# A change to a kernel

A Trainium2 kernel in raw Bass. Each change is traced through the code before it is run; then its result is given, and at the end why.

## The inputs

From the reference program:

~~~python
kernel_name = 'mk_adj_resnorm_d2_adj_r2_df4b3c'
_drawn_inputs = setup_inputs
def setup_inputs(seed: int=0):
    np.random.seed(seed)
    _w = jnp.asarray
    def _rec_inputs():
        import jax
        import jax.numpy as jnp
        _gk = jax.random.key(seed)
        x = -0.0002928 + 1 * jax.random.normal(jax.random.fold_in(_gk, 1), (4096, 256), jnp.float32)
        _a = jax.random.bernoulli(jax.random.fold_in(_gk, 2), 0.00195312, (4096, 4096))
        adj = _a.astype(jnp.int32)
        return (x, adj)
    x, adj = _rec_inputs()
    def _L0_gnn_setup():
        import jax, jax.numpy as jnp
        import numpy as np
        EPS = 1e-08
        key = jax.random.key(seed)
        k1, k2, k3 = jax.random.split(key, 3)
        N, IN_DIM, OUT_DIM = (4096, 256, 256)
        h = jax.random.normal(k1, (N, IN_DIM), dtype=jnp.float32)
        adj = jax.random.randint(k2, (N, N), 0, 2, dtype=jnp.int32)
        W = jax.random.normal(k3, (OUT_DIM, IN_DIM), dtype=jnp.float32) * (1.0 / np.sqrt(IN_DIM))
        return {'h': h, 'adj': adj, 'W': W}
    _L0_gnn_all = _L0_gnn_setup()
    _L0_gnn_in = {k: v for k, v in _L0_gnn_all.items() if k in ('W',)}
    del _L0_gnn_all
    def _L1_gnn_setup():
        import jax, jax.numpy as jnp
        import numpy as np
        N, D_IN, D_OUT = (4096, 256, 256)
        key = jax.random.key(seed)
        ks = jax.random.split(key, 8)
        scale_in = 1.0 / np.sqrt(D_IN)
        scale_cat = 1.0 / np.sqrt(2 * D_OUT)
        return {'x': jax.random.normal(ks[0], (N, D_IN), dtype=jnp.float32), 'adj': jax.random.randint(ks[1], (N, N), 0, 2, dtype=jnp.int32), 'W_self': jax.random.uniform(ks[2], (D_IN, D_OUT), jnp.float32, -scale_in, scale_in), 'b_self': jax.random.uniform(ks[3], (D_OUT,), jnp.float32, -scale_in, scale_in), 'W_nb': jax.random.uniform(ks[4], (D_IN, D_OUT), jnp.float32, -scale_in, scale_in), 'b_nb': jax.random.uniform(ks[5], (D_OUT,), jnp.float32, -scale_in, scale_in), 'W_comb': jax.random.uniform(ks[6], (2 * D_OUT, D_OUT), jnp.float32, -scale_cat, scale_cat), 'b_comb': jax.random.uniform(ks[7], (D_OUT,), jnp.float32, -scale_cat, scale_cat)}
    _L1_gnn_all = _L1_gnn_setup()
    _L1_gnn_in = {k: v for k, v in _L1_gnn_all.items() if k in ('W_self', 'b_self', 'W_nb', 'b_nb', 'W_comb', 'b_comb')}
    del _L1_gnn_all
    return {'x': x, 'adj': adj, 'L0_gnn_W': _L0_gnn_in['W'], 'L1_gnn_W_self': _L1_gnn_in['W_self'], 'L1_gnn_b_self': _L1_gnn_in['b_self'], 'L1_gnn_W_nb': _L1_gnn_in['W_nb'], 'L1_gnn_b_nb': _L1_gnn_in['b_nb'], 'L1_gnn_W_comb': _L1_gnn_in['W_comb'], 'L1_gnn_b_comb': _L1_gnn_in['b_comb']}
def setup_inputs(seed=0):
    import zlib
    import numpy as np
    out = dict(_drawn_inputs(seed))
    spreads = {}
    factors = {'L1_gnn_b_self': 6.224, 'L1_gnn_b_nb': 5.27, 'L1_gnn_b_comb': 3.169}
    for name, (base, spread) in spreads.items():
        noise = np.random.default_rng([zlib.crc32(name.encode()), seed]).standard_normal(out[name].shape)
        drawn = base * np.exp(spread * noise) if base else spread * noise
        out[name] = jnp.asarray(drawn.astype(out[name].dtype))
    for name, factor in factors.items():
        out[name] = (out[name] * factor).astype(out[name].dtype)
    return out
~~~

## The kernel

This version passes the check below. Parts that the changes do not touch are left out, as marked.

~~~python
import concourse.bass as bass
from concourse import mybir
from contextlib import ExitStack
import math
N, D, P = 4096, 256, 128
KD = D // P
NT = N // P
SUB = 4
SW = SUB * P
NS = N // SW
BITS = 8
NC = NT // BITS
UNITS = BITS // 2
UPS = NC * UNITS
QUARTER = N // 4
VW = 2 * D + 2
LOW = D + 2
EPS_SIM = 1e-8
EPS_LN = 1e-5
SIM_SCALE = 1024.0
VAL_TOP = 8192.0
X1_SCALE = 2048.0
MASK_ONE = 2.0
EXP_BIAS = -1.0 + 13.0 * math.log(2.0)
def gnn_kernel(nc, x, adj, w0, w_self, b_self, w_nb, b_nb, w_comb, b_comb, out):
    f32, f16, bf16 = mybir.dt.float32, mybir.dt.float16, mybir.dt.bfloat16
    u16, u8, i32 = mybir.dt.uint16, mybir.dt.uint8, mybir.dt.int32
    ALU, ACT, AX = mybir.AluOpType, mybir.ActivationFunctionType, mybir.AxisListType
    ds = bass.ds
    ctx = ExitStack()
    with ctx:
        def sb(name, shape, dt):
            return ctx.enter_context(nc.sbuf_tensor(name, shape, dt))
        def sem(name):
            return ctx.enter_context(nc.semaphore(name))
        X = sb("X", [P, NT, D], f32)
# ... lines 37 to 43 left out
        exps_split = sb("exps_split", [P, 2, 2, SUB, 2, P], f16)
# ... lines 45 to 81 left out
        bcomb_in = wst[:, 6, :]
        bcast = wstT[:, 6:8, :].rearrange("p a (b n) -> p (a b) n", n=P)
        mask_flat = mask[:, :, :].rearrange("p b w -> p (b w)")
        xT = mask_flat[:, 0:4 * SW].bitcast(f32).rearrange("p (t k n) -> p t k n", t=SUB, k=KD)
        unit = mask_flat[:, 4 * SW:8 * SW].bitcast(f16).rearrange("p (h t d) -> p h t d", h=2, t=SUB)
        mask16 = mask_flat.bitcast(f16).rearrange("p (b w) -> p b w", w=SW)
        mask_pairs = mask_flat.bitcast(f16).rearrange("p (q w) -> p q w", w=2 * SW)
        x1s = values
        Xc = X[:, :, :].rearrange("p (b c) d -> p c b d", c=NC)
        x1c = x1s[:, :, :].rearrange("p (b c) d -> p c b d", c=NC)
        late = similar[:, :, :, :].rearrange("p h k n -> p (h k n)").bitcast(f32)
        aggT = late[:, 0:1024].rearrange("p (k n) -> p k n", k=KD)
        x1T = late[:, 1024:2048].rearrange("p (t k n) -> p t k n", t=SUB, k=KD)
        feat = late[:, 2048:3072].rearrange("p (t d) -> p t d", d=D)
        result = late[:, 3072:4096].rearrange("p (t d) -> p t d", d=D)
        ps = ctx.enter_context(nc.psum_tensor("ps", [P, 8, 512], f32))
        ps_flat = ps[:, :, :].rearrange("p b w -> p (b w)")
        sim_ps = [ps_flat[:, 0:1024], ps_flat[:, 1024:2048]]
        word_ps = sim_ps[1].bitcast(bf16)
        out_ps = ps[:, 4:8, :]
        kept = nc.dram_tensor("kept_exps", (NS, NC, NS, P, SUB, 2, P), f16, kind="Internal").ap()
        x_first, x_rest, w_in, wc_in = sem("x_first"), sem("x_rest"), sem("w_in"), sem("wc_in")
        w0_ready = sem("w0_ready")
        consts, staged, ln_done = sem("consts"), sem("staged"), sem("layernorm_done")
        pool_step = sem("pool_step")
        w_t, w_tc = sem("w_transposed"), sem("w_copied")
        bc_done, fused, fused_copied = sem("bias_columns"), sem("weights_fused"), sem("fused_copied")
        xt_done, xt_copied = sem("x_transposed"), sem("x_copied")
        wh_done, wh_copied, sq_done = sem("wh_done"), sem("wh_copied"), sem("squares_done")
        n2_done, rn_done = sem("norm2_done"), sem("rnorm_done")
        unit_hi, unit_done = sem("unit_high"), sem("unit_done")
        ut_done, ut_copied = sem("unit_transposed"), sem("unit_copied")
        top_done, max_done, all_max, scale_done, vscale_done = (
            sem("row_max_done"), sem("max_done"), sem("all_max"), sem("scale_done"), sem("vscale_done"))
        vh_done, vl_done = sem("values_high"), sem("values_low")
        adj_ready = [sem("adj_ready0"), sem("adj_ready1")]
        bits_done, deg_done = sem("bits_done"), sem("deg_done")
        pairs_done, sums_done = sem("pairs_done"), sem("sums_done")
        kept_done = {b: sem(f"kept_done{b}") for b in range(1, NS)}
        mirror_ready = {b: sem(f"mirror_ready{b}") for b in range(NS - 1)}
        words_t, words_stored = sem("words_transposed"), sem("words_stored")
        unpacked, diag_done = sem("unpacked"), sem("diag_done")
        sims, exps, highs, lows, masked, attended = (
            sem("sims"), sem("exps"), sem("highs"), sem("lows"), sem("masked"), sem("attended"))
        rs_done, rs_scaled, attn_read = sem("rsum_done"), sem("rsum_scaled"), sem("attn_read")
        st_done, parts_done, var_done, rstd_done = (
            sem("stats_done"), sem("moment_parts"), sem("variance_done"), sem("rstd_done"))
        deg_sum, deg_max, rdeg_done = sem("deg_sum"), sem("deg_max"), sem("rdeg_done")
        x1_hi, x1_split = sem("x1_high"), sem("x1_split")
        mask_ready, mask_used = sem("mask_ready"), sem("mask_used")
        agg_copied = sem("agg_copied")
        x1t_done, x1t_copied = sem("x1_transposed"), sem("x1t_copied")
        feat_done, feat_b, feat_sum, feat_res = (
            sem("features_done"), sem("features_biased"), sem("features_summed"), sem("features_residual"))
        stored = sem("stored")
        block = ctx.enter_context(nc.Block())
        def since(eng, s, v):
            if not (isinstance(v, int) and v <= 0):
                eng.wait_ge(s, v)
        def pair_of(k):
            return UNITS - 1 - k % UNITS
        def computed(s, k):
            return [kk for kk in range(2) if 2 * pair_of(k) + kk >= s]
        def mirrored(s, k):
            return [kk for kk in range(2) if 2 * pair_of(k) + kk < s]
        def units_computed(s):
            return sum(1 for k in range(UNITS) if computed(s, k))
        def computed_before(s, c, k):
            return NC * sum(units_computed(i) for i in range(s)) + units_computed(s) * c + k
        VALUE_ORDER = [0] + list(range(NS - 1, 0, -1))
        def value_groups(k):
            return [(at, g) for at, g in enumerate(VALUE_ORDER)
                    if (g // 2 == pair_of(k) if g else k == 0)]
        def values_split(k):
            return sum(len(value_groups(i)) for i in range(k + 1))
        def unit_at(s, c, k):
            return UPS * s + UNITS * c + k
        def quarter(tile, r):
            return 4 * tile + r + 1
        @block.sync
        def _(sp):
            xv = x.rearrange("(t p) d -> p t d", p=P)
            sp.dma_start(stage[:, :, :], xv[:, 0:SUB, :]).then_inc(staged, 16)
            sp.dma_start(X[:, 0:2 * SUB, :], xv[:, 0:2 * SUB, :]).then_inc(x_first, 16)
            def load_adj(tile, r):
                sp.dma_start(adj_in[:, r % 2, :],
                             adj[ds(tile * P, P), r * QUARTER:(r + 1) * QUARTER]).then_inc(adj_ready[r % 2], 16)
            def next_adj(tile, r):
                sp.wait_ge(bits_done, quarter(tile, r))
                load_adj(tile if r < 2 else tile + 1, (r + 2) % 4)
            def stage_x(g):
                since(sp, xt_done, g)
                sp.dma_start(stage[:, :, :], X[:, ds(g * SUB, SUB), :]).then_inc(staged, 16)
            sp.wait_ge(x_first, 16)
            stage_x(1)
            sp.dma_start(X[:, 2 * SUB:NT, :], xv[:, 2 * SUB:NT, :]).then_inc(x_rest, 16)
            load_adj(0, 0)
            load_adj(0, 1)
            sp.wait_ge(x_rest, 16)
            with sp.Fori(2, NS - SUB + 1) as g:
                stage_x(g)
            with sp.Fori(0, SUB - 1) as t:
                stage_x(t + (NS - SUB + 1))
                for r in range(4):
                    next_adj(t, r)
            for r in range(4):
                next_adj(SUB - 1, r)
            def load_mirror(s, c, k):
                for kk in mirrored(s, k):
                    b = 2 * pair_of(k) + kk
                    since(sp, sims, unit_at(s, c, k) - 1)
                    sp.wait_ge(kept_done[s], 16 * NC * s)
                    sp.dma_start(mirror_in[:, k % 2, kk, :, :, :],
                                 kept[b, ds(c, 1), s, :, :, :, :].rearrange("o p t h n -> (o p) t h n")).then_inc(
                                     mirror_ready[b], 16)
            def keep_exps(s, c, k):
                for kk in computed(s, k):
                    b = 2 * pair_of(k) + kk
                    if b > s:
                        sp.wait_ge(lows, computed_before(s, c, k) + 1)
                        sp.dma_start(kept[s, :, b, :, ds(c, 1), :, :].rearrange("t p o h n -> p t (o h n)"),
                                     exps_split[:, k % 2, kk, :, :, :].rearrange("p t h n -> p t (h n)")).then_inc(
                                         kept_done[b], 16)
            def traffic(s, c):
                end = isinstance(c, int) and c == NC - 1
                for k in range(UNITS):
                    if k + 2 < UNITS:
                        load_mirror(s, c, k + 2)
                    elif not end:
                        load_mirror(s, c + 1, k - 2)
                    elif s + 1 < NS:
                        load_mirror(s + 1, 0, k - 2)
                    if s + 1 < NS and not (s + 2 == NS and end and k >= 2):
                        next_adj(SUB * (s + 1) + c, k)
                    keep_exps(s, c, k)
            for s in range(NS):
                with sp.Fori(0, NC - 1) as c:
                    traffic(s, c)
                traffic(s, NC - 1)
            def stage_x1(s):
                sp.dma_start(stage[:, :, :], X[:, ds(s * SUB, SUB), :]).then_inc(staged, 16)
            def store(s):
                sp.wait_ge(ln_done, NS + s + 1)
                sp.dma_start(out[ds(s * SW, SW), :].rearrange("(t p) d -> p t d", p=P),
                             result).then_inc(stored, 16)
            sp.wait_ge(ln_done, NS)
            stage_x1(0)
            with sp.Fori(1, NS) as s:
                sp.wait_ge(x1t_done, s)
                stage_x1(s)
# ... lines 232 to 235 left out
        def _(pool):
# ... lines 237 to 245 left out
            last.then_inc(consts, 1)
            with pool.Fori(0, NS) as g:
                pool.wait_ge(n2_done, g + 1)
                nc.gpsimd.tensor_tensor(out=rnorm[:], in0=rnorm[:], in1=minus_half[:], op=ALU.pow).then_inc(rn_done, 1)
            pool.wait_ge(max_done, 1)
            nc.gpsimd.partition_all_reduce(big[:, 1:2], big[:, 0:1], P, bass.bass_isa.ReduceOp.max).then_inc(all_max, 1)
            pool.wait_ge(all_max, 1)
            nc.gpsimd.tensor_tensor(out=big[:, 2:3], in0=big[:, 1:2], in1=minus_half[:, 0:1], op=ALU.pow)
            nc.gpsimd.tensor_tensor(out=big[:, 3:4], in0=big[:, 1:2], in1=plus_half[:], op=ALU.pow).then_inc(
                scale_done, 1)
            with pool.Fori(0, 2 * NS) as at:
                pool.wait_ge(var_done, at + 1)
                nc.gpsimd.tensor_tensor(out=rstd[:], in0=rstd[:], in1=minus_half[:], op=ALU.pow).then_inc(
                    rstd_done, 1)
        @block.tensor
        def _(pe):
            def transpose_weights(bank, w):
                for ko in range(KD):
                    for ki in range(KD):
                        last = nc.tensor.transpose(ps[:, bank, ki * D + ko * P:ki * D + (ko + 1) * P],
                                                   w[:, ko, ki * P:(ki + 1) * P], ident32[:])
                last.then_inc(w_t, 1)
# ... lines 268 to 270 left out
            def transpose_x(g):
                since(pe, xt_copied, g)
                pe.wait_ge(staged, 16 * g + 16)
                for t in range(SUB):
                    for k in range(KD):
                        at = (t * KD + k) * P
                        last = nc.tensor.transpose(ps_flat[:, at:at + P],
                                                   stage[:, t, k * P:(k + 1) * P], ident32[:])
                last.then_inc(xt_done, 1)
            def project(g):
                pe.wait_ge(xt_copied, g + 1)
                pe.wait_ge(w_tc, 1)
                since(pe, wh_copied, g)
                for t in range(SUB):
                    for k in range(KD):
                        last = nc.tensor.matmul(ps_flat[:, 1024 + t * D:1024 + (t + 1) * D], xT[:, t, k, :],
                                                w0T[:, k, :], start=(k == 0), stop=(k == KD - 1))
                last.then_inc(wh_done, 1)
            def transpose_unit(g):
                pe.wait_ge(unit_done, g + 1)
                since(pe, ut_copied, g)
                dst = ps_flat[:, 3072:4096].bitcast(f16)
                for h in range(2):
                    for k in range(KD):
                        for t in range(SUB):
                            at = (h * KD + k) * SW + t * P
                            last = nc.tensor.transpose(dst[:, at:at + P], unit[:, h, t, k * P:(k + 1) * P],
                                                       ident16[:])
                last.then_inc(ut_done, 1)
            transpose_x(0)
            transpose_x(1)
            project(0)
            with pe.Fori(1, NS - 1) as g:
                transpose_x(g + 1)
                project(g)
# ... lines 306 to 326 left out
            def similarities(s, c, k):
                n = unit_at(s, c, k)
                since(pe, masked, n - 1)
                for kk in mirrored(s, k):
                    b = 2 * pair_of(k) + kk
                    pe.wait_ge(mirror_ready[b], 16 * (NC * (s - b - 1) + c + 1))
                    dst = sim_ps[k % 2][:, kk * SW:(kk + 1) * SW].bitcast(f16)
                    for h in range(2):
                        for t in range(SUB):
                            at = h * SW + t * P
                            last = nc.tensor.transpose(dst[:, at:at + P], mirror_in[:, k % 2, kk, t, h, :], ident16[:])
                for kk in computed(s, k):
                    jb = NC * (2 * pair_of(k) + kk) + c
                    terms = [(hj, hi, d) for hj, hi in ((0, 0), (0, 1), (1, 0)) for d in range(KD)]
                    for i, (hj, hi, d) in enumerate(terms):
                        last = nc.tensor.matmul(sim_ps[k % 2][:, kk * SW:(kk + 1) * SW],
                                                similar[:, hj, d, ds(jb * P, P)],
                                                similar[:, hi, d, s * SW:(s + 1) * SW],
                                                start=(i == 0), stop=(i == len(terms) - 1))
                last.then_inc(sims, 1)
            def attend(s, c, k):
                n = unit_at(s, c, k)
                first = isinstance(c, int) and c == 0 and k == 0
                end = isinstance(c, int) and c == NC - 1 and k == UNITS - 1
                pe.wait_ge(masked, n + 1)
                if s == 0 and isinstance(c, int) and c == 0:
                    pe.wait_ge(vl_done, values_split(k))
                if first:
                    since(pe, attn_read, s)
                for kk in range(2):
                    jb = NC * (2 * pair_of(k) + kk) + c
                    row = values[:, ds(jb, 1), :].rearrange("p o w -> p (o w)")
                    for t in range(SUB):
                        hi = Ph[:, k, kk, t * P:(t + 1) * P]
                        lo = Pl[:, k, kk, t * P:(t + 1) * P]
                        nc.tensor.matmul(out_ps[:, t, 0:D + 1], hi, row[:, 0:D + 1],
                                         start=first and kk == 0, stop=False, skip_group_check=True)
                        nc.tensor.matmul(out_ps[:, t, 0:D], hi, row[:, LOW:LOW + D],
                                         start=False, stop=False, skip_group_check=True)
                        last = nc.tensor.matmul(out_ps[:, t, 0:D + 1], lo, row[:, 0:D + 1],
                                                start=False, stop=end and kk == 1, skip_group_check=True)
                last.then_inc(attended, 1)
            def transpose_words(s):
                pe.wait_ge(sums_done, 3 * SUB * (s + 1))
                since(pe, masked, UPS * s)
                for t in range(SUB):
                    for c in range(NC):
                        last = nc.tensor.transpose(word_ps[:, c * SW + t * P:c * SW + (t + 1) * P],
                                                   row_words[:, t, c * P:(c + 1) * P], identb[:])
                last.then_inc(words_t, 1)
            def attention_tile(s, begin):
                if begin:
                    pe.wait_ge(ut_copied, NS)
                else:
                    attend(s - 1, NC - 1, UNITS - 2)
                similarities(s, 0, 0)
                if begin:
                    pe.wait_ge(fused_copied, 2)
                transpose_words(s)
                if not begin:
                    attend(s - 1, NC - 1, UNITS - 1)
                pe.wait_ge(words_stored, 2 * s + 2)
                similarities(s, 0, 1)
                for q in range(2, UNITS):
                    similarities(s, 0, q)
                    attend(s, 0, q - 2)
                with pe.Fori(1, NC) as c:
                    for q in range(UNITS):
                        similarities(s, c, q)
                        attend(s, c - 1 if q < 2 else c, (q - 2) % UNITS)
            for s in range(NS):
                attention_tile(s, s == 0)
            for k in (UNITS - 2, UNITS - 1):
                attend(NS - 1, NC - 1, k)
            def aggregate(s, c, begin):
                first = isinstance(c, int) and c == 0
                end = isinstance(c, int) and c == NC - 1
                if begin:
                    pe.wait_ge(x1_split, 1 if first else c + 2)
                for b in range(BITS):
                    pe.wait_ge(mask_ready, BITS * (NC * s + c) + b + 1)
                    if begin and first and b == BITS - 1:
                        pe.wait_ge(x1_split, 2)
                    for k in range(KD):
                        for h in range(2):
                            jb = NC * b + c
                            at = (LOW if h else 0) + k * P
                            last = nc.tensor.matmul(ps[:, k, :],
                                                    x1s[:, ds(jb, 1), at:at + P].rearrange("p o n -> p (o n)"),
                                                    mask16[:, b, :],
                                                    start=first and b == 0 and h == 0,
                                                    stop=end and b == BITS - 1 and h == 1, skip_group_check=True)
                    last.then_inc(mask_used, 1)
            def transpose_x1(s):
                since(pe, x1t_copied, s)
                pe.wait_ge(staged, 16 * (NS + s + 1))
                for t in range(SUB):
                    for k in range(KD):
                        at = 1024 + (t * KD + k) * P
                        last = nc.tensor.transpose(
                            ps_flat[:, at:at + P],
                            stage[:, t, k * P:(k + 1) * P], ident32[:])
                last.then_inc(x1t_done, 1)
            def features(s):
                pe.wait_ge(x1t_copied, s + 1)
                pe.wait_ge(agg_copied, 2 * s + 2)
                since(pe, feat_sum, s)
                for t in range(SUB):
                    for k in range(KD):
                        nc.tensor.matmul(ps[:, 4 + t, 0:D], x1T[:, t, k, :], M1[:, k, :],
                                         start=(k == 0), stop=(k == KD - 1))
                    for k in range(KD):
                        last = nc.tensor.matmul(ps[:, 4 + t, D:2 * D], aggT[:, k, t * P:(t + 1) * P], M2[:, k, :],
                                                start=(k == 0), stop=(k == KD - 1))
                last.then_inc(feat_done, 1)
            def layer_tile(s, begin):
                if not begin:
                    pe.wait_ge(agg_copied, 2 * s)
                aggregate(s, 0, begin)
                if not begin:
                    features(s - 1)
                with pe.Fori(1, NC - 1) as c:
                    aggregate(s, c, begin)
                aggregate(s, NC - 1, begin)
                transpose_x1(s)
            layer_tile(0, True)
            with pe.Fori(1, NS) as s:
                layer_tile(s, False)
            features(NS - 1)
        @block.scalar
        def _(act):
            def rows(w):
                return w.rearrange("(k p) d -> p k d", p=P)
            act.dma_start(w0_in, rows(w0)).then_inc(w0_ready, 16)
            for dst, w in ((wself_in, w_self), (wnb_in, w_nb)):
                act.dma_start(dst, rows(w)).then_inc(w_in, 16)
            act.dma_start(wcomb_in, rows(w_comb)).then_inc(wc_in, 16)
            for i, b in enumerate((b_self, b_nb)):
                for k in range(KD):
                    act.dma_start(bcol[:, KD * i + k:KD * i + k + 1],
                                  b[k * P:(k + 1) * P].rearrange("(p o) -> p o", o=1)).then_inc(wc_in, 16)
            act.dma_start(bcomb_in, b_comb.rearrange("(o d) -> o d", o=1).broadcast_to([P, D])).then_inc(wc_in, 16)
            def keep_wh(g):
                act.wait_ge(wh_done, g + 1)
                wh = Wh[:, ds(g * SUB, SUB), :]
                nc.scalar.copy(wh, ps_flat[:, 1024:2048].rearrange("p (t d) -> p t d", d=D)).then_inc(wh_copied, 1)
                act.wait_ge(wh_copied, g + 1)
                for t in range(SUB):
                    last = nc.scalar.activation(sign_junk[:, t * D:(t + 1) * D],
                                                Wh[:, ds(g * SUB + t, 1), :].rearrange("p o d -> p (o d)"),
                                                ACT.Square, accum_out=norm2[:, ds(g * SUB + t, 1)])
                last.then_inc(sq_done, 1)
            def keep_unit(g):
                act.wait_ge(ut_done, g + 1)
                nc.scalar.copy(similar[:, :, :, ds(g * SW, SW)].rearrange("p h k n -> p (h k) n"),
                               ps_flat[:, 3072:4096].bitcast(f16).rearrange("p (a n) -> p a n", a=2 * KD)).then_inc(
                                   ut_copied, 1)
            def count_degree(tile, r, squared=None):
                act.wait_ge(bits_done, quarter(tile, r))
                act.wait_ge(sq_done, NS if squared is None else squared)
                since(act, deg_done, quarter(tile, r) - 1)
                nc.scalar.activation(sign_junk[:], bits[:, r % 2, :], ACT.Sign,
                                     accum_out=degree[:, ds(tile, 1), r:r + 1].rearrange("p o h -> p (o h)")
                                     ).then_inc(deg_done, 1)
            keep_wh(0)
            with act.Fori(1, NS - SUB - 1) as g:
                keep_wh(g)
                keep_unit(g - 1)
            with act.Fori(NS - SUB - 1, NS - 1) as g:
                keep_wh(g)
                keep_unit(g - 1)
                for r in range(4):
                    count_degree(g - (NS - SUB - 1), r, g + 1)
            keep_wh(NS - 1)
            keep_unit(NS - 2)
            for i, wT in enumerate((wselfT, wnbT)):
                act.wait_ge(w_t, 2 + i)
                nc.scalar.copy(wT, ps[:, 4 + i, :].rearrange("p (k d) -> p k d", k=KD)).then_inc(w_tc, 1)
            act.wait_ge(fused, 1)
            nc.scalar.copy(M1[:, :, :], ps[:, 4, :].rearrange("p (k d) -> p k d", k=KD))
            nc.scalar.copy(M2[:, :, :], ps[:, 5, :].rearrange("p (k d) -> p k d", k=KD)).then_inc(fused_copied, 1)
            keep_unit(NS - 1)
            def high_values(k):
                for _, g in value_groups(k):
                    nc.scalar.activation(values[:, g * SUB:(g + 1) * SUB, 0:D], Wh[:, g * SUB:(g + 1) * SUB, :],
                                         ACT.Copy, scale=big[:, 2:3]).then_inc(vh_done, 1)
            act.wait_ge(vscale_done, 1)
            high_values(0)
            def unit_exps(s, c, k):
                kks = computed(s, k)
                if not kks:
                    return
                f = computed_before(s, c, k)
                z = sim_ps[k % 2][:, kks[0] * SW:2 * SW]
                act.wait_ge(sims, unit_at(s, c, k) + 1)
                nc.scalar.activation(z, z, ACT.Exp, bias=exp_bias[:], scale=1.0 / SIM_SCALE ** 2).then_inc(exps, 1)
                act.wait_ge(exps, f + 1)
                since(act, masked, unit_at(s, c, k) - 1)
                for sp_, cp in (((s, c),) if k >= 2 else ((s, c - 1),)):
                    if isinstance(cp, int) and cp < 0:
                        sp_, cp = s - 1, NC - 1
                    if sp_ >= 0:
                        for kk in computed(sp_, k + 2):
                            b = 2 * pair_of(k + 2) + kk
                            if b > sp_:
                                act.wait_ge(kept_done[b], 16 * (NC * sp_ + cp + 1))
                nc.scalar.copy(exps_split[:, k % 2, kks[0]:2, :, 0, :].rearrange("p k t n -> p (k t) n"),
                               z.rearrange("p (t n) -> p t n", n=P)).then_inc(highs, 1)
            def iteration(s, c, begin):
                for k in range(UNITS):
                    if begin and k == 0:
                        act.wait_ge(words_t, s + 1)
                        act.wait_ge(vl_done, NS if s else 1)
                        nc.scalar.copy(words[:, s, 0, :], word_ps[:, 0:SW]).then_inc(words_stored, 1)
                    unit_exps(s, c, k)
                    if begin and k == 0:
                        nc.scalar.copy(words[:, s, 1:NC, :].rearrange("p c w -> p (c w)"),
                                       word_ps[:, SW:NC * SW]).then_inc(words_stored, 1)
                    if begin and s == 0 and k + 1 < UNITS:
                        high_values(k + 1)
                    if s + 1 < NS:
                        count_degree(SUB * (s + 1) + c, k)
            for s in range(NS):
                iteration(s, 0, True)
                with act.Fori(1, NC) as c:
                    iteration(s, c, False)
            def high_x1(c, b0, b1):
                nc.scalar.mul(x1c[:, c, b0:b1, 0:D], Xc[:, c, b0:b1, :], X1_SCALE).then_inc(x1_hi, 1)
            act.wait_ge(attended, UPS * NS)
            act.wait_ge(ln_done, NS - 1)
            high_x1(0, 0, BITS - 1)
            act.wait_ge(ln_done, NS)
            high_x1(0, BITS - 1, BITS)
            for c in range(1, NC):
                high_x1(c, 0, BITS)
            with act.Fori(0, NS) as s:
                act.wait_ge(mask_used, BITS * NC * (s + 1))
                since(act, feat_done, s)
                nc.scalar.mul(aggT[:, 0, :], ps[:, 0, :], 1.0 / (MASK_ONE * X1_SCALE)).then_inc(agg_copied, 1)
                act.wait_ge(x1t_done, s + 1)
                nc.scalar.copy(x1T, ps_flat[:, 1024:2048].rearrange("p (t k n) -> p t k n", t=SUB, k=KD)).then_inc(
                    x1t_copied, 1)
        @block.vector
        def _(dve):
            dve.wait_ge(w_t, 1)
            nc.vector.tensor_copy(w0T, ps[:, 4, :].rearrange("p (k d) -> p k d", k=KD)).then_inc(w_tc, 1)
            nc.vector.memset(values[:, :, D:D + 2], 1.0)
            def copy_xt(g):
                dve.wait_ge(xt_done, g + 1)
                since(dve, wh_done, g)
                nc.vector.tensor_copy(xT, ps_flat[:, 0:1024].rearrange("p (t k n) -> p t k n", t=SUB, k=KD)).then_inc(
                    xt_copied, 1)
            def guard_norms(g):
                dve.wait_ge(sq_done, g + 1)
                since(dve, unit_done, g)
                nc.vector.tensor_scalar(rnorm[:], norm2[:, ds(g * SUB, SUB)], EPS_SIM, 1.0 / SIM_SCALE ** 2,
                                        ALU.add, ALU.mult).then_inc(n2_done, 1)
            def split_units(g):
                dve.wait_ge(rn_done, g + 1)
                since(dve, ut_done, g)
                for t in range(SUB):
                    row = Wh[:, ds(g * SUB + t, 1), :].rearrange("p o d -> p (o d)")
                    last = nc.vector.tensor_scalar(unit[:, 0, t, :], row, rnorm[:, t:t + 1], None, ALU.mult)
                last.then_inc(unit_hi, 1)
                dve.wait_ge(unit_hi, g + 1)
                for t in range(SUB):
                    row = Wh[:, ds(g * SUB + t, 1), :].rearrange("p o d -> p (o d)")
                    last = nc.vector.scalar_tensor_tensor(unit[:, 1, t, :], row, rnorm[:, t:t + 1],
                                                          unit[:, 0, t, :], ALU.mult, ALU.subtract)
                last.then_inc(unit_done, 1)
            def pack(tile, r):
                m = quarter(tile, r)
                dve.wait_ge(adj_ready[r % 2], 16 * (2 * tile + r // 2) + 16)
                since(dve, deg_done, m - 2)
                since(dve, pairs_done, m - 2)
                for i in range(2):
                    last = nc.vector.tensor_scalar(bits[:, r % 2, i * SW:(i + 1) * SW],
                                                   adj_in[:, r % 2, i * SW:(i + 1) * SW],
                                                   0, float(2 ** (2 * r + i)), ALU.is_gt, ALU.mult)
                last.then_inc(bits_done, 1)
                dve.wait_ge(bits_done, m)
                since(dve, sums_done, 3 * tile + r - 1)
                nc.vector.tensor_tensor(out=pair[:, r % 2, :], in0=bits[:, r % 2, 0:SW],
                                        in1=bits[:, r % 2, SW:2 * SW], op=ALU.add).then_inc(pairs_done, 1)
                dve.wait_ge(pairs_done, m)
            def add_pair(s, t, r):
                tile = SUB * s + t
                if r == 0:
                    return
                if r == 1:
                    since(dve, words_t, s)
                row = row_words[:, ds(t, 1), :].rearrange("p o w -> p (o w)")
                if r > 1:
                    dve.wait_ge(sums_done, 3 * tile + r - 1)
                nc.vector.tensor_tensor(out=row, in0=pair[:, 0, :] if r == 1 else row, in1=pair[:, r % 2, :],
                                        op=ALU.add).then_inc(sums_done, 1)
            copy_xt(0)
# ... lines 624 to 627 left out
            last.then_inc(bc_done, 1)
            with dve.Fori(0, NS - SUB - 1) as g:
                copy_xt(g + 1)
                guard_norms(g)
                split_units(g)
            def group_and_words(g):
                copy_xt(g + 1)
                for r in range(4):
                    pack(g - (NS - SUB - 1), r)
                    add_pair(0, g - (NS - SUB - 1), r)
                    if r == 1:
                        guard_norms(g)
                split_units(g)
            group_and_words(NS - SUB - 1)
            with dve.Fori(NS - SUB, NS - 1) as g:
                group_and_words(g)
            guard_norms(NS - 1)
            dve.wait_ge(sq_done, NS)
            nc.vector.tensor_reduce(out=big[:, 0:1], in_=norm2[:], op=ALU.max, axis=AX.X).then_inc(top_done, 1)
            dve.wait_ge(top_done, 1)
            nc.vector.tensor_scalar(big[:, 0:1], big[:, 0:1], EPS_SIM, None, ALU.add).then_inc(max_done, 1)
            split_units(NS - 1)
            dve.wait_ge(fused, 1)
            nc.vector.tensor_tensor(out=bias[:], in0=ps[:, 3, 0:D], in1=bcomb_in, op=ALU.add).then_inc(
                fused_copied, 1)
            dve.wait_ge(scale_done, 1)
            nc.vector.tensor_scalar(big[:, 2:3], big[:, 2:3], VAL_TOP, None, ALU.mult)
            nc.vector.tensor_scalar(big[:, 3:4], big[:, 3:4], 1.0 / VAL_TOP, None, ALU.mult).then_inc(vscale_done, 1)
            dve.wait_ge(vscale_done, 1)
            def low_values(k):
                for at, g in value_groups(k):
                    dve.wait_ge(vh_done, at + 1)
                    nc.vector.scalar_tensor_tensor(values[:, g * SUB:(g + 1) * SUB, LOW:LOW + D],
                                                   Wh[:, g * SUB:(g + 1) * SUB, :], big[:, 2:3],
                                                   values[:, g * SUB:(g + 1) * SUB, 0:D],
                                                   ALU.mult, ALU.subtract).then_inc(vl_done, 1)
            low_values(0)
            def unpack(s, c, k):
                n = unit_at(s, c, k)
                since(dve, masked, n - (UNITS - 1))
                w = words[:, s, ds(c, 1), :].rearrange("p a w -> p (a w)")
                for b in (2 * pair_of(k), 2 * pair_of(k) + 1):
                    last = nc.vector.tensor_scalar(mask[:, b, :], w, 14 - b, 0x4000,
                                                   ALU.logical_shift_left, ALU.bitwise_and)
                last.then_inc(unpacked, 1)
                if s // 2 == pair_of(k):
                    dve.wait_ge(unpacked, n + 1)
                    own = mask16[:, s, ds(c * P, P)]
                    nc.vector.tensor_tensor(out=own, in0=own, in1=diag2[:], op=ALU.max).then_inc(diag_done, 1)
            def unit_low(s, c, k):
                kks = computed(s, k)
                if not kks:
                    return
                dve.wait_ge(highs, computed_before(s, c, k) + 1)
                split = exps_split[:, k % 2, kks[0]:2, :, :, :].rearrange("p k t h n -> p (k t) h n")
                z = sim_ps[k % 2][:, kks[0] * SW:2 * SW].rearrange("p (t n) -> p t n", n=P)
                nc.vector.tensor_tensor(out=split[:, :, 1, :], in0=z, in1=split[:, :, 0, :],
                                        op=ALU.subtract).then_inc(lows, 1)
            def unit_mask(s, c, k):
                n = unit_at(s, c, k)
                dve.wait_ge(unpacked, n + 1)
                if s // 2 == pair_of(k):
                    dve.wait_ge(diag_done, NC * s + c + 1)
                since(dve, attended, n - (UNITS - 1))
                if mirrored(s, k):
                    dve.wait_ge(sims, n + 1)
                for kk in mirrored(s, k):
                    exps_t = sim_ps[k % 2][:, kk * SW:(kk + 1) * SW].bitcast(f16)
                    for h, dst in enumerate((Ph, Pl)):
                        last = nc.vector.tensor_tensor(out=dst[:, k, kk, :], in0=exps_t[:, h * SW:(h + 1) * SW],
                                                       in1=mask16[:, 2 * pair_of(k) + kk, :], op=ALU.mult)
                kks = computed(s, k)
                if kks:
                    dve.wait_ge(lows, computed_before(s, c, k) + 1)
                    b = 2 * pair_of(k)
                    m = mask16[:, b + kks[0]:b + 2, :].rearrange("p k (t n) -> p (k t) n", n=P)
                    split = exps_split[:, k % 2, kks[0]:2, :, :, :].rearrange("p k t h n -> p (k t) h n")
# ... lines 705 to 709 left out
            def read_attention(s):
# ... lines 711 to 714 left out
                dve.wait_ge(rs_done, s + 1)
                nc.vector.tensor_scalar(rsum[:], rsum[:], big[:, 3:4], None, ALU.mult).then_inc(rs_scaled, 1)
                dve.wait_ge(rs_scaled, s + 1)
                for t in range(SUB):
# ... lines 719 to 722 left out
            def moments_of(tiles, at):
# ... lines 724 to 733 left out
                dve.wait_ge(parts_done, 2 * at + 1)
                nc.vector.tensor_scalar(mean[:], mean_sum[:], 0.5, None, ALU.mult)
                nc.vector.tensor_tensor(out=gap2[:], in0=mean_gap[:], in1=mean_gap[:], op=ALU.mult)
                nc.vector.tensor_scalar(squares[:], squares[:], 1.0 / D, EPS_LN, ALU.mult, ALU.add).then_inc(
# ... lines 738 to 741 left out
            def normalise(dst, tiles, at):
                dve.wait_ge(rstd_done, at + 1)
                for t in range(SUB):
                    last = nc.vector.tensor_scalar(dst(t), tiles(t), mean[:, t:t + 1], rstd[:, t:t + 1],
                                                   ALU.subtract, ALU.mult)
                last.then_inc(ln_done, 1)
            def x_tile(s):
                return lambda t: X[:, ds(SUB * s + t, 1), :].rearrange("p o d -> p (o d)")
            def mixed_tile(t):
                return mixed[:, t, :]
            def iteration(s, c, finish):
                for k in range(UNITS):
                    if finish and k == 0:
                        dve.wait_ge(words_stored, 2 * s + 1)
                    elif finish and k == 1:
                        dve.wait_ge(words_stored, 2 * s + 2)
                    unpack(s, c, k)
                    unit_low(s, c, k)
                    unit_mask(s, c, k)
                    if finish and s > 0 and k == 0:
                        read_attention(s - 1)
                    if s + 1 < NS:
                        pack(SUB * (s + 1) + c, k)
                        add_pair(s + 1, c, k)
                    if finish and s > 0 and k == 1:
                        dve.wait_ge(attn_read, s)
                        moments_of(mixed_tile, s - 1)
                    if finish and s > 0 and k == 3:
                        normalise(x_tile(s - 1), mixed_tile, s - 1)
                    if finish and s == 0 and k + 1 < UNITS:
                        low_values(k + 1)
            for s in range(NS):
                iteration(s, 0, True)
                with dve.Fori(1, NC) as c:
                    iteration(s, c, False)
            def unpack_late(s, c, begin):
                w = words[:, ds(s, 1), ds(c, 1), :].rearrange("p o a w -> p (o a w)")
                for b in range(BITS):
                    if not begin:
                        dve.wait_ge(mask_used, BITS * (NC * s + c - 1) + b + 1)
                    nc.vector.tensor_scalar(mask[:, b, :], w, 14 - b, 0x4000,
                                            ALU.logical_shift_left, ALU.bitwise_and).then_inc(mask_ready, 1)
            dve.wait_ge(deg_done, 4 * NT)
            nc.vector.tensor_reduce(out=rdeg[:], in_=degree[:], op=ALU.add, axis=AX.X).then_inc(deg_sum, 1)
            dve.wait_ge(deg_sum, 1)
            nc.vector.tensor_scalar(rdeg[:], rdeg[:], 1.0, None, ALU.max).then_inc(deg_max, 1)
            dve.wait_ge(deg_max, 1)
            nc.vector.reciprocal(rdeg[:], rdeg[:]).then_inc(rdeg_done, 1)
            dve.wait_ge(masked, UPS * NS)
            unpack_late(0, 0, True)
            def low_x1(c, b0, b1, at):
                dve.wait_ge(x1_hi, at)
                nc.vector.scalar_tensor_tensor(x1c[:, c, b0:b1, LOW:LOW + D], Xc[:, c, b0:b1, :], X1_SCALE,
                                               x1c[:, c, b0:b1, 0:D], ALU.mult, ALU.subtract).then_inc(x1_split, 1)
# ... lines 796 to 804 left out
            def keep_aggregate(s):
                dve.wait_ge(mask_used, BITS * NC * (s + 1))
                since(dve, feat_done, s)
                nc.vector.tensor_scalar(aggT[:, 1, :], ps[:, 1, :], 1.0 / (MASK_ONE * X1_SCALE), None,
                                        ALU.mult).then_inc(agg_copied, 1)
            def sum_features(s):
# ... lines 811 to 822 left out
                nc.vector.scalar_tensor_tensor(feat, feat, 0.0, X[:, ds(SUB * s, SUB), :],
                                               ALU.max, ALU.add).then_inc(feat_res, 1)
            def finish_features(s):
                dve.wait_ge(feat_res, s + 1)
                moments_of(lambda t: feat[:, t, :], NS + s)
                since(dve, stored, 16 * s)
                normalise(lambda t: result[:, t, :], lambda t: feat[:, t, :], NS + s)
            def layer_tile(s, begin):
                if not begin:
                    unpack_late(s, 0, False)
                unpack_late(s, 1, False)
                if not begin:
                    sum_features(s - 1)
                unpack_late(s, 2, False)
                if not begin:
                    finish_features(s - 1)
                unpack_late(s, 3, False)
                keep_aggregate(s)
            layer_tile(0, True)
            with dve.Fori(1, NS) as s:
                layer_tile(s, False)
            sum_features(NS - 1)
            finish_features(NS - 1)
_INS = ['x', 'adj', 'L0_gnn_W', 'L1_gnn_W_self', 'L1_gnn_b_self', 'L1_gnn_W_nb', 'L1_gnn_b_nb',
        'L1_gnn_W_comb', 'L1_gnn_b_comb']
def kernel(**inputs):
    import numpy as _np
    import concourse.bacc as _bacc
    from concourse import mybir as _mybir
    from concourse.bass_utils import run_bass_kernel_spmd as _run
    nc = _bacc.Bacc("TRN2", target_bir_lowering=False, num_devices=1)
    arrays, args = {}, []
    for name in _INS:
        a = _np.ascontiguousarray(inputs[name])
        arrays[f"in_{name}_dram"] = a
        args.append(nc.dram_tensor(f"in_{name}_dram", a.shape, _mybir.dt.from_np(a.dtype), kind="ExternalInput").ap())
    args.append(nc.dram_tensor("out_0_dram", (N, D), _mybir.dt.float32, kind="ExternalOutput").ap())
    gnn_kernel(nc, *args)
    r = _run(nc, [arrays], core_ids=[0])
    return r.results[0]["out_0_dram"]
~~~

## The check

Each version is built for the chip and then run in the instruction-level simulator with its race detector on. The run must end, and the outputs must be finite and agree with the reference within bounds. A version can fail by a data race, a semaphore race, a deadlock, NaN or inf, wrong values, a read of memory that it has not written, or a refusal by the build. The simulator fills memory that was never written with NaN and refuses most reads of bytes that still belong to an earlier tile.

## Change 1, to the kernel above

~~~diff
--- before.py
+++ after.py
@@ -492,11 +492,15 @@
             with act.Fori(1, NS - SUB - 1) as g:
                 keep_wh(g)
                 keep_unit(g - 1)
-            with act.Fori(NS - SUB - 1, NS - 1) as g:
+            with act.Fori(NS - SUB - 1, NS - 2) as g:
                 keep_wh(g)
                 keep_unit(g - 1)
                 for r in range(4):
                     count_degree(g - (NS - SUB - 1), r, g + 1)
+            keep_wh(NS - 2)
+            keep_unit(NS - 3)
+            for r in range(3):
+                count_degree(SUB - 1, r, NS - 1)
             keep_wh(NS - 1)
             keep_unit(NS - 2)
             for i, wT in enumerate((wselfT, wnbT)):
@@ -544,8 +548,9 @@
                                        word_ps[:, SW:NC * SW]).then_inc(words_stored, 1)
                     if begin and s == 0 and k + 1 < UNITS:
                         high_values(k + 1)
-                    if s + 1 < NS:
-                        count_degree(SUB * (s + 1) + c, k)
+                    tile = SUB * (s + 1) + c
+                    if s + 1 < NS or (begin and k == 0):
+                        count_degree(tile if k else tile - 1, (k - 1) % 4)
             for s in range(NS):
                 iteration(s, 0, True)
                 with act.Fori(1, NC) as c:
~~~

### Trace

1. Hunk by hunk.
   - Hunk 1: the ACT loop `Fori(NS - SUB - 1, NS - 1)` (g=3..6) becomes g=3..5. Trip 6 is unrolled as `keep_wh(6)`, `keep_unit(5)` and `count_degree(3, r, 7)` for r=0..2. It touches `sign_junk`, `bits`, `degree`, `deg_done`, `bits_done` and `sq_done`.
   - Hunk 2: in `iteration`, unit k counts `(tile - 1, 3)` for k=0, otherwise `(tile, k - 1)`. One extra call happens for s=7, c=0, k=0.

2. Is each quarter counted once and in order?
   - The preamble gives quarters 1..12, then 13, 14, 15.
   - s=0, c=0: k=0 has tile=4, so (3,3) is quarter 16. Then k=1..3 give (4,0), (4,1), (4,2), quarters 17..19.
   - c=1, k=0 has tile=5, so (4,3) is quarter 20.
   - s=3, c=2 has tile 18: (17,3), (18,0), (18,1), (18,2), quarters 72..75.
   - s=6, c=3, k=3 is (31,2), quarter 127.
   - s=7, c=0, k=0 has tile=32, so (31,3) is quarter 128. Later trips have begin False, or k>0, so no (32,...) is reached.
   - All 128 `degree` entries are written, and tile index 31 is the largest.

3. Own waits of the counts. `since(act, deg_done, quarter - 1)` asks for exactly the number of earlier counts: 15 for quarter 16, 127 for quarter 128. The unrolled trip passes `squared`=7, as g+1 did for g=6, and `keep_wh(6)` brings `sq_done` to 7. Inside `iteration` the default is 8, reached by `keep_wh(7)`. These are satisfiable.

4. Can DVE overwrite `bits` before the later count has read it? `pack` waits `deg_done >= m - 2`, and the slot is r%2.
   - pack(4,0), m=17, overwrites the slot of quarter 15 and needs 15. The preamble supplies it.
   - pack(4,1), m=18, overwrites quarter 16 and needs 16, the moved count.
   - In a middle unit, m overwrites m-2 and waits for count m-2.
   - At s=7 nothing packs, so quarter 128 stays in slot 1.
   The line `since(dve, deg_done, m - 2)` closes this at any lag.

5. Does the smaller slack make a cycle? DVE unit n packs m and needs count m-2. ACT performs that count at the end of unit n-1 (unit n now counts m-1).
   - For pack(4,1) at k=1, count 16 sits in ACT k=0 after `unit_exps(0,0,0)`, the word copies and `high_values(1)`. The count needs `bits_done` 16, from the DVE preamble.
   - ACT k=0 needs `words_t` 1 (from `sums_done` 12, all preamble adds), `sims`, and nothing of DVE k=1.
   - pack(4,2) needs 17, ACT k=1, which needs `bits_done` 17 from DVE k=0.
   So every edge between the packs and the counts goes to an earlier unit.

6. The SP path: `next_adj` at unit n waits for pack n, and `keep_exps` n follows it. ACT `unit_exps` at n+2 waits `kept_done` for unit n. That needs pack n, hence count m-2 at ACT unit n-1. `load_mirror` for n+2 sits in SP unit n before that pack wait. SP unit n-1 needs only ACT unit n-2. No loop forms.

7. The tile boundary: `transpose_words(s)` needs the last pack of tile s-1, m=16(s+1), which needs count m-2 from ACT unit 14 of s-1. The delayed count itself comes after ACT's `words_t` wait at k=0 of s, and the transposes do not depend on it. DVE pack at k=0 of s needs the count that ACT made at unit 15. For s=7, `bits_done` 128 came at DVE s=6, c=3, k=3. This closes too.

8. Preamble on DVE: pack(3,3), m=16, needs 14 and gets it from count(3,1). `guard_norms(6)` after r=1 needs `sq_done` 7, given by `keep_wh(6)` ahead of the counts. No block.

9. `sign_junk` order: count(3,2) is followed by the Squares of `keep_wh(7)`. Those wait `wh_copied` 8, posted on completion of a copy issued behind the count; the Trainium skill's PSUM page calls the ScalarE queue strict FIFO. The moved count 16 waits `sq_done` 8 before overwriting the junk, and `deg_done` 15. Ordered.

10. Does another buffer alias `bits` or `sign_junk`? Those allocations are left out. Counts already run in s=0 at the same position, with `bits` slot 0. In s=7, k=0 the printed DVE work is the kind done in s=1..6, and ACT's `high_x1` waits for `attended`. No printed new overlap.

11. The reader of `degree` waits `deg_done, 4 * NT` = 128, met by the s=7 count, which ACT reaches without DVE's tail. Indices `tile - 1` with a loop variable are affine, like `c - 1` used elsewhere. No PSUM operand is added.

12. Weighing: the riskiest new access is the late read of `bits` slot 1 for quarter 16 against pack(4,1), closed by `since(dve, deg_done, m - 2)`. The last count is covered by the 128 wait. No fault was found, so the forecast is a pass.

Verdict before the run: it passes the check (chance of passing: 94 in 100).

### Result

The version failed with a data race.

~~~text
RaceCondition: Single-core race (core 0)
WRITE(exps_split) without proper synchronization with prior op READ(exps_split) that updates kept_done4 to 208, but this WRITE only waited on kept_done4 >= 192. The prior op is SDMA packets on HWDGE queue of SP (qSPDynamicHW) engines 0,1,2,3,4,5,6,7,8,9,10,11,12,13,14,15 (#167 on engine 0).
Prior Instruction I-621 :  SP DMACopy out=[dt.float16@kept_exps_set:R[SP_tmp_619][[1024, 128], [1048576, 4], [1, 256]], R64[SP_bcreg1_lo:SP_bcreg1_hi]] in=[dt.float16@exps_split_set+2048:[[4096, 128], [256, 4], [1, 256]], R64[SP_bcreg1_lo:SP_bcreg1_hi]] queue=qSPDynamicHW mode=Copy oob_is_err=True cce_op=AluOpType.bypass single_packet=False ant_dge_precooked=True  update:S[kept_done4]+=16
Current Instruction I-7885 : ACT TensorCopy wait:S[masked]>=R[Activation_tmp_7882] out=[dt.float16@exps_split_set+2048:[[4096, 128], [256, 8], [1, 128]]] in=[dt.float32@ps_set+1024:[[4096, 128], [1, 1024]]]  update:S[highs]++1
~~~

## Trying a fix

The read is SP's kept DMA from slot 1 of `exps_split`; 208 = 16·13 makes it s=3, c=0, k=1, b=4, while the write is ordered only after 192, the twelve keeps of s=0..2. The write is ACT's high copy at s=3, c=1, k=1. `unit_exps` waits there for `computed(3, 3)`, which is empty, and unit k=3 returned early, so only the `masked` wait remains. Before, the count in unit n+3 waited for a pack whose `adj` load SP issued after keep n on the same rings, so the keep's reads came first. `count_degree(tile if k else tile - 1, (k - 1) % 4)` waits for one load earlier, issued before keep n. Units k=0 and 1 also get a wait for their own previous keep; slot 1 has the same gap at the crossing into s=4. Waiting at the copy leaves the delayed counts intact.

~~~diff
--- before.py
+++ after.py
@@ -531,8 +531,9 @@
                         sp_, cp = s - 1, NC - 1
                     if sp_ >= 0:
-                        for kk in computed(sp_, k + 2):
-                            b = 2 * pair_of(k + 2) + kk
-                            if b > sp_:
-                                act.wait_ge(kept_done[b], 16 * (NC * sp_ + cp + 1))
+                            for q in ((k + 2,) if k >= 2 else (k, k + 2)):
+                                for kk in computed(sp_, q):
+                                    b = 2 * pair_of(q) + kk
+                                    if b > sp_:
+                                        act.wait_ge(kept_done[b], 16 * (NC * sp_ + cp + 1))
                 nc.scalar.copy(exps_split[:, k % 2, kks[0]:2, :, 0, :].rearrange("p k t n -> p (k t) n"),
                                z.rearrange("p (t n) -> p t n", n=P)).then_inc(highs, 1)
~~~

At s=3, c=1, k=1 the added pass over `computed(3, 1)` waits for `kept_done4` and `kept_done5` at 208, so both reads are finished before the copy. At s=4, c=0 it asks for 256, which s=3, c=3 supplies. Each awaited keep lies at least four units back and needs only older ACT work, so no cycle appears. The remaining risk is another ordering that the earlier count supplied, or an alias in the left-out allocations. Chance of passing: 88 in 100.

The patched version passed the check.

The pass confirms that the added waits close every reuse of `exps_split` that the check watched; the patched version was not run on a chip. It cures the fault and keeps the delayed counts. Where unit `k + 2` computes, the wait on `k` is redundant, since unit `k + 2` has already waited for that keep. "only the `masked` wait remains" omits the `sims` and `exps` waits, which do not order this keep either. "at least four units back" holds for the added waits; the older ones reach two.

## Why change 1 failed

The deciding rule, from the message and the Trainium skill's DMA page, is that a compute engine may overwrite a buffer that an SP DMA reads only after a wait implying that the DMA has read it. Within one queue of one DMA engine, by that page, the completion of a later descriptor implies that earlier ones have finished reading. The keep and the `adj` load use the same queue and all sixteen engines, so the full count of the load covered the keep's reads before the change. At s=2 the `kept_done[3]` wait still gives it; at s=3 no unit-2 block is kept. Without either cover a chip could store overwritten exponentials; this was not run on one.

The trace in hindsight. Step 6 went wrong. It followed `keep_exps` and "`unit_exps` at n+2 waits `kept_done` for unit n", but only in search of a cycle, and assumed that wait exists for every unit. Evaluating `computed(3, 3)` and listing the writers of slot 1 would have shown a reuse with no direct wait. Its "SP unit n-1 needs only ACT unit n-2" is also false: `keep_exps` in SP unit n-1 waits for `lows`, which follows the `highs` of ACT unit n-1 wherever that unit is kept. That edge closes no loop.

Steps 2 to 5 checked the shifted count for `bits`, for `degree` and for cycles alone. None asked what else the earlier `act.wait_ge(bits_done, quarter(tile, r))` had ordered on ACT. Comparing 69 with 68 in unit (3,1,0), and the SP order `next_adj` before `keep_exps`, would have shown the loss. Step 12 therefore named the wrong riskiest access: `exps_split` was at stake. The counts in steps 2 to 4 stand.

To carry over. When a change makes a queue wait for an older semaphore value, list the later accesses, on that queue and on queues that wait for it, that relied on the newer one. Include writes that must follow a DMA read covered only through the order of the DMA queue. Check each buffer-reuse guard in the trips where an intermediate user of the buffer drops out.
